# GNN kernel: logit PSUM ordering, stage order of the second attention pass, and the outer residual layernorm

A Trainium2 kernel in raw Bass, reviewed for correctness before it was run.

## The reference

~~~python
import numpy as np
import jax
import jax.numpy as jnp
def _softmax(x, axis=-1):
    return jax.nn.softmax(x, axis=axis)
def _gelu(x):
    return jax.nn.gelu(x, approximate=True)
def _silu(x):
    return jax.nn.silu(x)
def _sigmoid(x):
    return jax.nn.sigmoid(x)
def _layernorm(x, axis=-1, eps=1e-05):
    m = jnp.mean(x, axis=axis, keepdims=True)
    v = jnp.var(x, axis=axis, keepdims=True)
    return (x - m) / jnp.sqrt(v + eps)
def _scatter_add(tgt, idx, src, axis=0):
    return tgt.at[idx].add(src)
def _segment_sum(src, seg, n):
    return jax.ops.segment_sum(src, seg, n)
kernel_name = 'mk_gnn_resnorm_d4_gnn_r8_efe94e'
def setup_inputs(seed: int=0):
    np.random.seed(seed)
    _w = jnp.asarray
    def _rec_inputs():
        import jax
        import jax.numpy as jnp
        _gk = jax.random.key(seed)
        x = -0.0003713 + 1 * jax.random.normal(jax.random.fold_in(_gk, 1), (6250, 128), jnp.float32)
        src = jax.random.randint(jax.random.fold_in(_gk, 2), (200000,), 0, 6250, jnp.int32)
        dst = jnp.minimum((6250 * jax.random.uniform(jax.random.fold_in(_gk, 3), (200000,)) ** 2.0).astype(jnp.int32), 49999)
        _o = jnp.argsort(dst, stable=True)
        src = src[_o]
        dst = dst[_o]
        edge_attr_3 = 0.00011001 + 1.00018 * jax.random.normal(jax.random.fold_in(_gk, 11), (200000, 3), jnp.float32)
        edge_weight = jax.random.uniform(jax.random.fold_in(_gk, 13), (200000,), jnp.float32, 0.0, 0.999999)
        return (x, src, dst, edge_attr_3, edge_weight)
    x, src, dst, edge_attr_3, edge_weight = _rec_inputs()
    def _L0_gnn_setup():
        import jax, jax.numpy as jnp
        import numpy as np
        N_NODES = 12500
        N_CLIQUES = 6250
        N_EDGES = 200000
        D_IN = 128
        D_OUT = 128
        key = jax.random.key(seed)
        k1, k2, k3, k4, k5, k6 = jax.random.split(key, 6)
        x = jax.random.normal(k1, (N_NODES, D_IN), dtype=jnp.float32)
        x_clique = jax.random.normal(k2, (N_CLIQUES, D_IN), dtype=jnp.float32)
        node_idx = jax.random.randint(k3, (N_EDGES,), 0, N_NODES, dtype=jnp.int64)
        clique_idx = jax.random.randint(k4, (N_EDGES,), 0, N_CLIQUES, dtype=jnp.int64)
        node2clique_index = jnp.stack([node_idx, clique_idx], axis=0)
        W = jax.random.normal(k5, (D_OUT, D_IN), dtype=jnp.float32) * (1.0 / np.sqrt(D_IN))
        b = jax.random.normal(k6, (D_OUT,), dtype=jnp.float32) * 0.01
        return {'x': x, 'x_clique': x_clique, 'node2clique_index': node2clique_index, 'W': W, 'b': b}
    _L0_gnn_all = _L0_gnn_setup()
    _L0_gnn_in = {k: v for k, v in _L0_gnn_all.items() if k in ('x_clique', 'W', 'b')}
    del _L0_gnn_all
    def _L1_gnn_setup():
        import jax, jax.numpy as jnp
        import numpy as np
        N = 12500
        E = 400000
        F_IN = 128
        F_OUT = 128
        key = jax.random.key(seed)
        k1, k2, k3, k4 = jax.random.split(key, 4)
        x = jax.random.normal(k1, (N, F_IN), dtype=jnp.float32)
        edge_index = jax.random.randint(k2, (2, E), 0, N, dtype=jnp.int64)
        W = jax.random.normal(k3, (F_IN, F_OUT), dtype=jnp.float32) * 0.05
        b = jax.random.normal(k4, (F_OUT,), dtype=jnp.float32) * 0.05
        return {'x': x, 'edge_index': edge_index, 'W': W, 'b': b}
    _L1_gnn_all = _L1_gnn_setup()
    _L1_gnn_in = {k: v for k, v in _L1_gnn_all.items() if k in ('W', 'b')}
    del _L1_gnn_all
    def _L2_gnn_setup():
        import jax, jax.numpy as jnp
        import numpy as np
        N, E0, F_IN, HEADS, C = (6250, 100000, 128, 4, 32)
        HC = HEADS * C
        NEG_SLOPE = 0.2
        def gatv2_block(x, edge_index, lin_l_w, lin_l_b, lin_r_w, lin_r_b, att, conv_bias, lin_w, lin_b, bn_gamma, bn_beta):
            n = x.shape[0]
            xl = (x @ lin_l_w.T + lin_l_b).reshape(n, HEADS, C)
            xr = (x @ lin_r_w.T + lin_r_b).reshape(n, HEADS, C)
            ar = jnp.arange(n, dtype=edge_index.dtype)
            src = jnp.concatenate([edge_index[0], ar])
            dst = jnp.concatenate([edge_index[1], ar])
            m = jax.nn.leaky_relu(xl[src] + xr[dst], NEG_SLOPE)
            alpha = jnp.sum(m * att, axis=-1)
            amax = jax.ops.segment_max(alpha, dst, num_segments=n)
            ealpha = jnp.exp(alpha - amax[dst])
            denom = jax.ops.segment_sum(ealpha, dst, num_segments=n)
            w = ealpha / (denom[dst] + 1e-16)
            out = jax.ops.segment_sum(xl[src] * w[:, :, None], dst, num_segments=n)
            h = out.reshape(n, HC) + conv_bias
            h = jax.nn.relu(h)
            mu = jnp.mean(h, axis=0)
            var = jnp.mean(jnp.square(h - mu), axis=0)
            h = (h - mu) * jax.lax.rsqrt(var + 1e-05) * bn_gamma + bn_beta
            return h @ lin_w.T + lin_b
        key = jax.random.key(seed)
        ks = jax.random.split(key, 12)
        x = jax.random.normal(ks[0], (N, F_IN), dtype=jnp.float32)
        src = jax.random.randint(ks[1], (E0,), 0, N)
        off = jax.random.randint(ks[2], (E0,), 1, N)
        dst = (src + off) % N
        edge_index = jnp.stack([src, dst]).astype(jnp.int64)
        edge_attr = jax.random.uniform(ks[3], (E0,), dtype=jnp.float32)
        s = 1.0 / np.sqrt(F_IN)
        lin_l_w = jax.random.uniform(ks[4], (HC, F_IN), minval=-s, maxval=s)
        lin_l_b = jnp.zeros((HC,), jnp.float32)
        lin_r_w = jax.random.uniform(ks[5], (HC, F_IN), minval=-s, maxval=s)
        lin_r_b = jnp.zeros((HC,), jnp.float32)
        att = jax.random.normal(ks[6], (1, HEADS, C)) * 0.1
        conv_bias = jnp.zeros((HC,), jnp.float32)
        s2 = 1.0 / np.sqrt(HC)
        lin_w = jax.random.uniform(ks[7], (HC, HC), minval=-s2, maxval=s2)
        lin_b = jax.random.uniform(ks[8], (HC,), minval=-s2, maxval=s2)
        bn_gamma = jnp.ones((HC,), jnp.float32)
        bn_beta = jnp.zeros((HC,), jnp.float32)
        return dict(x=x, edge_index=edge_index, edge_attr=edge_attr, lin_l_w=lin_l_w, lin_l_b=lin_l_b, lin_r_w=lin_r_w, lin_r_b=lin_r_b, att=att, conv_bias=conv_bias, lin_w=lin_w, lin_b=lin_b, bn_gamma=bn_gamma, bn_beta=bn_beta)
    _L2_gnn_all = _L2_gnn_setup()
    _L2_gnn_in = {k: v for k, v in _L2_gnn_all.items() if k in ('lin_l_w', 'lin_l_b', 'lin_r_w', 'lin_r_b', 'att', 'conv_bias', 'lin_w', 'lin_b', 'bn_gamma', 'bn_beta')}
    del _L2_gnn_all
    def _L3_gnn_setup():
        import jax, jax.numpy as jnp
        import numpy as np
        T, D, E, DE = (6250, 128, 200000, 3)
        EPS = 1e-05
        key = jax.random.key(seed)
        ks = jax.random.split(key, 8)
        H = jax.random.normal(ks[0], (T, D), dtype=jnp.float32)
        edge_index = jax.random.randint(ks[1], (2, E), 0, T, dtype=jnp.int64)
        edge_attr = jax.random.normal(ks[2], (E, DE), dtype=jnp.float32)
        s1 = 1.0 / np.sqrt(D + DE)
        s2 = 1.0 / np.sqrt(D)
        W1 = jax.random.uniform(ks[3], (D + DE, D), minval=-s1, maxval=s1, dtype=jnp.float32)
        b1 = jax.random.uniform(ks[4], (D,), minval=-s1, maxval=s1, dtype=jnp.float32)
        W2 = jax.random.uniform(ks[5], (D, D), minval=-s2, maxval=s2, dtype=jnp.float32)
        b2 = jax.random.uniform(ks[6], (D,), minval=-s2, maxval=s2, dtype=jnp.float32)
        gamma = jnp.ones((D,), dtype=jnp.float32)
        beta = jnp.zeros((D,), dtype=jnp.float32)
        return {'H': H, 'edge_index': edge_index, 'edge_attr': edge_attr, 'W1': W1, 'b1': b1, 'W2': W2, 'b2': b2, 'gamma': gamma, 'beta': beta}
    _L3_gnn_all = _L3_gnn_setup()
    _L3_gnn_in = {k: v for k, v in _L3_gnn_all.items() if k in ('W1', 'b1', 'W2', 'b2', 'gamma', 'beta')}
    del _L3_gnn_all
    return {'x': x, 'src': src, 'dst': dst, 'edge_attr_3': edge_attr_3, 'edge_weight': edge_weight, 'L0_gnn_x_clique': _L0_gnn_in['x_clique'], 'L0_gnn_W': _L0_gnn_in['W'], 'L0_gnn_b': _L0_gnn_in['b'], 'L1_gnn_W': _L1_gnn_in['W'], 'L1_gnn_b': _L1_gnn_in['b'], 'L2_gnn_lin_l_w': _L2_gnn_in['lin_l_w'], 'L2_gnn_lin_l_b': _L2_gnn_in['lin_l_b'], 'L2_gnn_lin_r_w': _L2_gnn_in['lin_r_w'], 'L2_gnn_lin_r_b': _L2_gnn_in['lin_r_b'], 'L2_gnn_att': _L2_gnn_in['att'], 'L2_gnn_conv_bias': _L2_gnn_in['conv_bias'], 'L2_gnn_lin_w': _L2_gnn_in['lin_w'], 'L2_gnn_lin_b': _L2_gnn_in['lin_b'], 'L2_gnn_bn_gamma': _L2_gnn_in['bn_gamma'], 'L2_gnn_bn_beta': _L2_gnn_in['bn_beta'], 'L3_gnn_W1': _L3_gnn_in['W1'], 'L3_gnn_b1': _L3_gnn_in['b1'], 'L3_gnn_W2': _L3_gnn_in['W2'], 'L3_gnn_b2': _L3_gnn_in['b2'], 'L3_gnn_gamma': _L3_gnn_in['gamma'], 'L3_gnn_beta': _L3_gnn_in['beta']}
def reference(x, src, dst, edge_attr_3, edge_weight, L0_gnn_x_clique, L0_gnn_W, L0_gnn_b, L1_gnn_W, L1_gnn_b, L2_gnn_lin_l_w, L2_gnn_lin_l_b, L2_gnn_lin_r_w, L2_gnn_lin_r_b, L2_gnn_att, L2_gnn_conv_bias, L2_gnn_lin_w, L2_gnn_lin_b, L2_gnn_bn_gamma, L2_gnn_bn_beta, L3_gnn_W1, L3_gnn_b1, L3_gnn_W2, L3_gnn_b2, L3_gnn_gamma, L3_gnn_beta):
    import jax
    import jax.numpy as jnp
    def _L0_gnn_ref(x, x_clique, node2clique_index, W, b):
        import jax, jax.numpy as jnp
        import numpy as np
        N_NODES = 12500
        N_CLIQUES = 6250
        N_EDGES = 200000
        D_IN = 128
        D_OUT = 128
        node_idx = node2clique_index[0]
        clique_idx = node2clique_index[1]
        n_nodes = x.shape[0]
        gathered = x_clique[clique_idx]
        summed = jax.ops.segment_sum(gathered, node_idx, num_segments=n_nodes)
        count = jax.ops.segment_sum(jnp.ones((gathered.shape[0],), dtype=x_clique.dtype), node_idx, num_segments=n_nodes)
        mean = summed / jnp.maximum(count, 1.0)[:, None]
        out = mean @ W.T + b
        return out
    def _L1_gnn_ref(x, edge_index, W, b):
        import jax, jax.numpy as jnp
        import numpy as np
        N = 12500
        E = 400000
        F_IN = 128
        F_OUT = 128
        num_nodes = x.shape[0]
        loop = jnp.arange(num_nodes, dtype=edge_index.dtype)
        row = jnp.concatenate([edge_index[0], loop])
        col = jnp.concatenate([edge_index[1], loop])
        deg = jax.ops.segment_sum(jnp.ones_like(row, dtype=x.dtype), row, num_segments=num_nodes)
        deg_inv_sqrt = jnp.where(deg > 0, jax.lax.rsqrt(deg), 0.0)
        norm = deg_inv_sqrt[row] * deg_inv_sqrt[col]
        h = x @ W + b
        msgs = h[col] * norm[:, None]
        out = jax.ops.segment_sum(msgs, row, num_segments=num_nodes)
        return out
    def _L2_gnn_ref(x, edge_index, edge_attr, lin_l_w, lin_l_b, lin_r_w, lin_r_b, att, conv_bias, lin_w, lin_b, bn_gamma, bn_beta):
        import jax, jax.numpy as jnp
        import numpy as np
        N, E0, F_IN, HEADS, C = (6250, 100000, 128, 4, 32)
        HC = HEADS * C
        NEG_SLOPE = 0.2
        def gatv2_block(x, edge_index, lin_l_w, lin_l_b, lin_r_w, lin_r_b, att, conv_bias, lin_w, lin_b, bn_gamma, bn_beta):
            n = x.shape[0]
            xl = (x @ lin_l_w.T + lin_l_b).reshape(n, HEADS, C)
            xr = (x @ lin_r_w.T + lin_r_b).reshape(n, HEADS, C)
            ar = jnp.arange(n, dtype=edge_index.dtype)
            src = jnp.concatenate([edge_index[0], ar])
            dst = jnp.concatenate([edge_index[1], ar])
            m = jax.nn.leaky_relu(xl[src] + xr[dst], NEG_SLOPE)
            alpha = jnp.sum(m * att, axis=-1)
            amax = jax.ops.segment_max(alpha, dst, num_segments=n)
            ealpha = jnp.exp(alpha - amax[dst])
            denom = jax.ops.segment_sum(ealpha, dst, num_segments=n)
            w = ealpha / (denom[dst] + 1e-16)
            out = jax.ops.segment_sum(xl[src] * w[:, :, None], dst, num_segments=n)
            h = out.reshape(n, HC) + conv_bias
            h = jax.nn.relu(h)
            mu = jnp.mean(h, axis=0)
            var = jnp.mean(jnp.square(h - mu), axis=0)
            h = (h - mu) * jax.lax.rsqrt(var + 1e-05) * bn_gamma + bn_beta
            return h @ lin_w.T + lin_b
        return gatv2_block(x, edge_index, lin_l_w, lin_l_b, lin_r_w, lin_r_b, att, conv_bias, lin_w, lin_b, bn_gamma, bn_beta)
    def _L3_gnn_ref(H, edge_index, edge_attr, W1, b1, W2, b2, gamma, beta):
        import jax, jax.numpy as jnp
        import numpy as np
        T, D, E, DE = (6250, 128, 200000, 3)
        EPS = 1e-05
        src, dst = (edge_index[0], edge_index[1])
        Hj = H[src]
        feat = jnp.concatenate([Hj, edge_attr], axis=-1)
        h = jax.nn.gelu(feat @ W1 + b1, approximate=False)
        m = h @ W2 + b2
        agg = jax.ops.segment_sum(m, dst, num_segments=H.shape[0])
        x = H + agg
        mu = jnp.mean(x, axis=-1, keepdims=True)
        var = jnp.mean((x - mu) ** 2, axis=-1, keepdims=True)
        return (x - mu) * jax.lax.rsqrt(var + EPS) * gamma + beta
    edge_index = jnp.stack([src, dst])
    x = _layernorm(x + _L0_gnn_ref(x, L0_gnn_x_clique, edge_index, L0_gnn_W, L0_gnn_b), axis=-1)
    x = _layernorm(x + _L1_gnn_ref(x, edge_index, L1_gnn_W, L1_gnn_b), axis=-1)
    x = _layernorm(x + _L2_gnn_ref(x, edge_index, edge_weight, L2_gnn_lin_l_w, L2_gnn_lin_l_b, L2_gnn_lin_r_w, L2_gnn_lin_r_b, L2_gnn_att, L2_gnn_conv_bias, L2_gnn_lin_w, L2_gnn_lin_b, L2_gnn_bn_gamma, L2_gnn_bn_beta), axis=-1)
    x = _layernorm(x + _L3_gnn_ref(x, edge_index, edge_attr_3, L3_gnn_W1, L3_gnn_b1, L3_gnn_W2, L3_gnn_b2, L3_gnn_gamma, L3_gnn_beta), axis=-1)
    return x
_drawn_inputs = setup_inputs
def setup_inputs(seed=0):
    import zlib
    import numpy as np
    out = dict(_drawn_inputs(seed))
    spreads = {'L2_gnn_lin_l_b': (0.0, 0.1),
     'L2_gnn_lin_r_b': (0.0, 0.8),
     'L2_gnn_conv_bias': (0.0, 0.1),
     'L2_gnn_bn_gamma': (1.0, 0.2),
     'L2_gnn_bn_beta': (0.0, 0.1),
     'L3_gnn_gamma': (1.0, 0.2),
     'L3_gnn_beta': (0.0, 0.1)}
    factors = {}
    for name, (base, spread) in spreads.items():
        noise = np.random.default_rng([zlib.crc32(name.encode()), seed]).standard_normal(out[name].shape)
        drawn = base * np.exp(spread * noise) if base else spread * noise
        out[name] = jnp.asarray(drawn.astype(out[name].dtype))
    for name, factor in factors.items():
        out[name] = (out[name] * factor).astype(out[name].dtype)
    return out
~~~

## The kernel before

This version failed with a data race:

~~~text
PsumBankConflict: PSUM bank conflict (core 0): DVE READ(ps) and the earlier Activation READ(ps) both use PSUM bank 4, partitions 0-31, and nothing orders them: the earlier instruction is Activation instruction #3669 and engine DVE is only synchronized with Activation instructions through #3668. Two engines may not access one 2048-byte PSUM bank within the same 32-partition quadrant at the same time, reads included and whether or not their bytes overlap (here partitions 0-127 on Activation and 0-127 on DVE): the bank is one single-ported RAM per partition and the hardware does not arbitrate. On trn2 the NEFF runs to completion and NRT reports TRAINIUM_NC_ERROR_TYPE_PSUM_COLLISION (NRT_EXEC_COMPLETED_WITH_ERR, code 1004), a colliding read can return corrupted data and a colliding Activation or DVE write is mostly dropped; measured for every pairing of a PE write, an Activation read or write and a DVE read or write in one block, clean across quadrants and across banks. Order the two with a semaphore wait, or put them on different banks. (neuron-cc's scheduler fences such pairs, in a pass concourse does not run; Tile serializes the accesses to each PSUM bank.)
Prior Instruction I-2050 : ACT Activation wait:S[l2a_logits_made]>=839 out=[dt.float32@alp_set+6704:[[6720, 128], [1, 8]]] in=[dt.float32@ps_set+2048:[[4096, 128], [1, 8]], 0, 1, 0] func=ActivationFunctionType.Copy  update:S[l2a_logits_kept]++1
[cut]
~~~

Parts that the change does not touch are left out, as marked.

~~~python
from contextlib import ExitStack
import concourse.bass as bass
from concourse import mybir
F32 = mybir.dt.float32
I32 = mybir.dt.int32
ALU = mybir.AluOpType
ACT = mybir.ActivationFunctionType
AX = mybir.AxisListType
ET = mybir.EngineType
P = 128
D = 128
N = 6250
E = 200000
H, C = 4, 32
FULL = N // P
REST = N - FULL * P
NB = 49
NW = NB + 1
NC = 1568
LASTC = E - (P - 1) * NC
PADNODE = NB * P - 1
PAIR = 2 * P
BODY = 8
NP = -(-((P * NC + NB * (PAIR - 1)) // PAIR + 1) // BODY) * BODY
T = 2 * NP
WS, WD = 4, 8
AW = D + H
ONE = D
EPS = 1e-5
LOW = -1e30
RING = 4
CONSTS = 9
FILLS = 6
BIG = max(NB * H * P, NW * AW + NC * (WS + WD))
def gnn_kernel(nc, a, out):
    with ExitStack() as ctx:
        def sb(name, shape, dt=F32):
            return ctx.enter_context(nc.sbuf_tensor(name, shape, dt))
        def sem(name):
            return ctx.enter_context(nc.semaphore(name))
        recs_dram = nc.dram_tensor("recs_dram", [P, T, WS], F32).ap()
        recd_dram = nc.dram_tensor("recd_dram", [P, T, WD], F32).ap()
        tab1 = nc.dram_tensor("tab1", [NW * P, D], F32).ap()
        tab2 = nc.dram_tensor("tab2", [NW * P, D], F32).ap()
        tab3 = nc.dram_tensor("tab3", [NW * P, D], F32).ap()
        rows2 = nc.dram_tensor("rows2", [P, NP, 2 * D], F32).ap()
# ... lines 47 to 65 left out
        FT = T // 10
# ... lines 67 to 106 left out
        ps = ctx.enter_context(nc.psum_tensor("ps", [P, 8, 512], F32))
# ... lines 108 to 170 left out
        c_msg = sem("l3_gelu_made")
        def steps(eng, n, unroll, stages, regs=None):
            def load(first, count, lag_reg=None):
                e, bid_row = regs[0], regs[1]
# ... lines 175 to 250 left out
        def _(sp):
# ... lines 252 to 271 left out
            for u in range(2):
                sp.dma_start(w31b[u * WD + 2:u * WD + 5, u, :], a["L3_gnn_W1"][D:D + 3, :]).then_inc(s_load, 16)
            for h in range(H):
                sp.dma_start(attm[C * h:C * h + C, h:h + 1],
# ... lines 276 to 280 left out
            def stage(order, src, words):
                sp.wait_ge(s_rank, order + 1)
                def move(i, h):
                    if order or later(i, h, 2, 2):
                        sp.wait_ge(s_scat[h], 64 * (order * NC // 8 + i))
                    sp.dma_start(records(h, words), src[:, bass.ds(i * 8 + 4 * h, 4), :]).then_inc(s_stage[h], 16)
                steps(sp, NC // 4, 2, [(0, move)])
            stage(0, recs, WS)
            sp.wait_ge(s_eac, 3)
            stage(1, recd, WD)
            sp.wait_ge(ready["x_zero"], 1)
            sp.dma_start(x[:, 0:FULL, :], a["x"][0:FULL * P, :].rearrange("(w p) f -> p w f", p=P)).then_inc(s_x, 16)
# ... lines 293 to 295 left out
            def stream(pas, dram, words):
                def load(i, k):
                    sp.dma_start(records(k, words), dram[:, bass.ds((i * BODY + 2 * k) * 2, 4), :]).then_inc(pas.rec[k], 16)
                for k in range(4):
                    load(0, k)
                with sp.Fori(1, NP // BODY) as i:
                    for k in range(4):
                        sp.wait_ge(pas.used, i * BODY + 2 * k + 2 - BODY)
                        load(i, k)
            stream(pa0, recs_dram, WS)
            sp.wait_ge(ready["l1_rows"], 1)
            sp.dma_start(ntab(tab1), xr[:]).then_inc(s_tab, 16)
            stream(pa1, recs_dram, WS)
            sp.dma_start(bc[:, 0, :], a["L2_gnn_att"].rearrange("a h c -> (a h c)").partition_broadcast(P)).then_inc(s_vec, 16)
            sp.wait_ge(ready["l2_left"], 1)
            sp.dma_start(ntab(tab2), tmp).then_inc(s_tab, 16)
            def load2(pas, i, k):
                sp.dma_start(records(k, WD), recd_dram[:, bass.ds((i * BODY + 2 * k) * 2, 4), :]).then_inc(pas.rec[k], 16)
            def keep(i, q):
                s = q % RING
# ... lines 316 to 321 left out
            for k in range(4):
                load2(pa2, 0, k)
            last = NP // BODY - 1
            for q in range(BODY):
                keep(0, q)
# ... lines 327 to 339 left out
            for s in range(RING):
                sp.wait_ge(s_kept[s], 16 * NP // RING)
            sp.wait_ge(ready["l2_sums"], 1)
            def again(i, q):
                s = q % RING
                if q % 2 == 0:
                    if later(i, q, BODY, BODY):
                        sp.wait_ge(pb2.oh, i * BODY + q + 2 - BODY)
                    load2(pb2, i, q // 2)
                if later(i, q, BODY, RING):
                    sp.wait_ge(b_msg, i * BODY + q - RING + 1)
                sp.dma_start(g[:, s, :, 0:D], rows2[:, bass.ds(i * BODY + q, 1), :].rearrange("p a (t f) -> p (a t) f", t=2))\
                    .then_inc(pb2.got[s], 16)
            steps(sp, NP, BODY, [(0, again)])
            sp.wait_ge(ready["l2_sums_done"], 1)
            sp.dma_start(tmp, ntab(tab2)).then_inc(s_tab, 16)
            for n, name in enumerate(("L2_gnn_conv_bias", "L2_gnn_bn_gamma")):
                sp.dma_start(bc[:, n, :], a[name].partition_broadcast(P)).then_inc(s_vec, 16)
            sp.wait_ge(ready["l2_conv_bias_used"], 1)
            sp.dma_start(bc[:, 0, :], a["L2_gnn_bn_beta"].partition_broadcast(P)).then_inc(s_vec, 16)
            sp.wait_ge(ready["l3_rows"], 1)
            sp.dma_start(ntab(tab3), xr[:]).then_inc(s_tab, 16)
            sp.dma_start(bc[:, 0, :], a["L3_gnn_b2"].partition_broadcast(P)).then_inc(s_vec, 16)
            sp.dma_start(bc[:, 1, :], a["L3_gnn_gamma"].partition_broadcast(P)).then_inc(s_vec, 16)
            stream(pa3, recd_dram, WD)
            sp.wait_ge(ready["l3_b2_used"], 1)
            sp.dma_start(bc[:, 0, :], a["L3_gnn_beta"].partition_broadcast(P)).then_inc(s_vec, 16)
            sp.wait_ge(ready["out"], 1)
            sp.dma_start(out[0:FULL * P, :].rearrange("(w p) f -> p w f", p=P), x[:, 0:FULL, :]).then_inc(s_done, 16)
# ... lines 369 to 371 left out
        def _(pool):
# ... lines 373 to 387 left out
            gp.memset(g[:, :, :, ONE:ONE + 1], 1.0).then_inc(s_const, 1)
            gp.iota(iotap, [[1, NP]], base=0, channel_multiplier=0, allow_small_or_imprecise_dtypes=True).then_inc(s_const, 1)
            pool.wait_ge(s_const, CONSTS - 2)
            gp.affine_select(out=ident[:], in_=ident[:], compare_op=ALU.not_equal, fill=1.0, base=0,
# ... lines 392 to 394 left out
            def scatter(order, words, dram):
                table = dram.rearrange("p t w -> (p t) w")
                def tiles(i, h):
                    pool.wait_ge(s_stage[h], 16 * (order * NC // 8 + i + 1))
                    pool.sem_inc(s_clear, 1)
                    for t in range(4):
                        r = record(h, t, words)
                        gp.indirect_dma_start(
                            out=table, out_offset=bass.IndirectOffsetOnAxis(ap=r[:, words - 1:words].bitcast(I32), axis=0),
                            in_=r, in_offset=None).then_inc(s_scat[h], 16)
                steps(pool, NC // 4, 2, [(0, tiles)])
            def gathers(pas, words, table, kept=None):
                def pair(i, q):
# ... lines 408 to 410 left out
                    if later(i, q, BODY, RING):
                        pool.wait_ge(pas.used, i * BODY + q - RING + 1)
                        if kept is not None:
                            pool.wait_ge(kept[s], 16 * (i * 2 + q // RING))
                    pool.sem_inc(s_clear, 1)
                    for u in range(2):
                        gp.indirect_dma_start(
                            out=g[:, s, u, 0:D], out_offset=None, in_=table,
                            in_offset=bass.IndirectOffsetOnAxis(
                                ap=record(k, 2 * (q % 2) + u, words)[:, 0:1].bitcast(I32), axis=0)).then_inc(pas.got[s], 16)
                steps(pool, NP, BODY, [(0, pair)])
            pool.wait_ge(s_filled, 320)
            scatter(0, WS, recs_dram)
            scatter(1, WD, recd_dram)
            gathers(pa0, WS, a["L0_gnn_x_clique"])
            pool.wait_ge(s_tab, 16)
            gathers(pa1, WS, tab1)
            pool.wait_ge(s_tab, 32)
            gathers(pa2, WD, tab2, s_kept)
            pool.wait_ge(s_tab, 64)
            gathers(pa3, WD, tab3)
        @block.scalar
        def _(act):
# ... lines 434 to 440 left out
            for k, dst in enumerate((w0t[:], wlrt[:, 0:D], wlrt[:, D:2 * D], lint[:])):
                act.wait_ge(s_wt, k + 1)
                sc.activation(dst, ps[:, k, 0:P], ACT.Copy).then_inc(s_wtc, 1)
            def roots(n):
                act.wait_ge(s_sq, n + 1)
                sc.activation(st[:, 3, :], st[:, 2, :], ACT.Sqrt).then_inc(s_sd, 1)
            roots(0)
            act.wait_ge(ready["l0_mean"], 1)
            project_act(0, acc[:, :, 0:D], act)
            roots(1)
            act.wait_ge(ready["l1_in"], 1)
            project_act(1, x, act)
            roots(2)
            act.wait_ge(ready["l2_in"], 1)
            project_act(2, x, act)
            act.wait_ge(ready["l2_go"], 1)
            def window_w(i, q, w):
                j = i * BODY + q
                if later(i, q, BODY, 2):
                    act.wait_ge(pa2.used, j - 1)
                sc.activation(xb[:, q % 2, :], row(xr, w), ACT.Copy)
                act.wait_ge(s_tr, j + 1)
                sc.activation(oht[:, q % 2, :], ps[:, q % 2, 0:PAIR], ACT.Copy).then_inc(s_trc, 1)
            def summed(i, q):
                j = i * BODY + q
                act.wait_ge(pa2.used, j + 1)
                if later(i, q, BODY, 2):
                    act.wait_ge(s_lr, j - 1)
                sc.activation(zt[:, q % 2, :], ps[:, 2 + q % 2, 0:PAIR], ACT.Copy).then_inc(s_zc, 1)
            def logits(i, q):
                j = i * BODY + q
                act.wait_ge(s_al, j + 1)
                sc.activation(alpha[:, bass.ds(j, 1), :].rearrange("p a c -> p (a c)"),
                              ps[:, 4 + q % 2, 0:2 * H], ACT.Copy).then_inc(s_alc, 1)
            steps(act, NP, BODY, [(0, window_w), (1, summed), (2, logits)], (ET.Activation, bids[32:33, :], 0))
            act.wait_ge(s_rm, 2 * NP)
            for s in range(RING):
                act.wait_ge(s_kept[s], 16 * NP // RING)
            def fixmax(i, q):
                w = i * 2 + q
                if later(i, q, 2, 2):
                    act.wait_ge(s_rt, w - 1)
                sc.activation(rfix[:, q, :], row(rmax, w), ACT.Copy).then_inc(s_rc, 1)
            steps(act, NB - 1, 2, [(0, fixmax)])
            fixmax(NB // 2, 0)
            act.wait_ge(ready["l2_sums"], 1)
# ... lines 487 to 492 left out
            def weights(i, q):
                j = i * BODY + q
                act.wait_ge(b_sub, j + 1)
                if later(i, q, BODY, 2):
                    act.wait_ge(pb2.used, j - 1)
                sc.activation(msg[:, q % 2, :, D:AW], ea8[:, q % 2, :].rearrange("p (t h) -> p t h", t=2),
                              ACT.Exp).then_inc(b_exp, 1)
            steps(act, NP, BODY, [(0, turned), (1, weights)])
            act.wait_ge(ready["l2_sums_done"], 1)
            sc.activation(eself, eself, ACT.Exp).then_inc(s_exs, 1)
            act.wait_ge(s_sq, 4)
            sc.activation(msg[:, 0, 1, 0:D], msg[:, 0, 0, 0:D], ACT.Sqrt).then_inc(s_sd, 1)
            act.wait_ge(ready["l2_norm"], 1)
            project_act(3, tmp, act)
            roots(4)
            act.wait_ge(ready["l3_in"], 1)
            project_act(4, x, act)
            act.wait_ge(ready["l3_rows"], 1)
            def turned3(i, q):
                j = i * BODY + q
                act.wait_ge(c_tr, j + 1)
                if later(i, q, BODY, 2):
                    act.wait_ge(c_z, j - 1)
                sc.activation(zt[0:2 * WD, q % 2, 0:P], ps[0:2 * WD, q % 2, 0:P], ACT.Copy).then_inc(c_trc, 1)
            def gelu(i, q):
                j = i * BODY + q
                act.wait_ge(c_z, j + 1)
                if later(i, q, BODY, 2):
                    act.wait_ge(pa3.used, j - 1)
                sc.activation(msg[:, q % 2, :, 0:D], ps[:, 2 + q % 2, 0:PAIR].rearrange("p (t f) -> p t f", t=2),
                              ACT.Gelu).then_inc(c_msg, 1)
            steps(act, NP, BODY, [(0, turned3), (1, gelu)])
            act.wait_ge(ready["l3_sums"], 1)
            project_act(5, acc[:, :, 0:D], act)
            roots(5)
        @block.tensor
        def _(pe):
            mm = nc.tensor.matmul
            pe.wait_ge(s_load, 19 * 16)
            pe.wait_ge(s_const, CONSTS)
            for k in range(4):
                nc.tensor.transpose(ps[:, k, 0:P], wraw[:, k, :], ident[:]).then_inc(s_wt, 1)
            for order in range(2):
                pe.wait_ge(s_cnt, order + 1)
                if order:
                    pe.wait_ge(s_cmpr, 1)
                mm(ps[:, 4, 0:NB], ltri, cnt[:, 0:NB], start=True, stop=True)
                mm(ps[:, 5, 0:NB], ones[:], cnt[:, 0:NB], start=True, stop=True).then_inc(s_pre, 1)
                pe.wait_ge(s_cum, order + 1)
                mm(ps[0:NB, 6, 0:1], st[0:1, 2, 0:NB], ones[0:1, 0:1], start=True, stop=True).then_inc(s_pre, 1)
                pe.wait_ge(s_cmp, order + 1)
                for n in range(2):
                    last = mm(ps[0:1, 4 + n, 0:NP // 2], ones[0:NB - 1, 0:1], mask[0:NB - 1, n * NP // 2:(n + 1) * NP // 2],
                              start=True, stop=True)
                last.then_inc(s_cmpd, 1)
            def plain_pass(pas):
                def sums(i, q):
                    j = i * BODY + q
                    pe.wait_ge(pas.oh, j + 1)
                    pe.wait_ge(pas.got[q % RING], 32 * (i * 2 + q // RING + 1))
                    if later(i, q, BODY, 2):
                        pe.wait_ge(pas.acc, j - 1)
                    for u in range(2):
                        last = mm(ps[:, 6 + q % 2, 0:D + 1], oh[:, q % 2, u, :], g[:, q % RING, u, 0:D + 1],
                                  start=(u == 0), stop=(u == 1))
                    last.then_inc(pas.used, 1)
                steps(pe, NP, BODY, [(0, sums)])
            plain_pass(pa0)
            pe.wait_ge(s_wtc, 4)
# ... lines 562 to 575 left out
            def add(i, q):
# ... lines 577 to 581 left out
                for u in range(2):
                    z = ps[:, 2 + q % 2, u * P:u * P + P]
                    mm(z, xb[:, q % 2, :], oht[:, q % 2, u * P:u * P + P], start=True, stop=False)
                    last = mm(z, g[:, q % RING, u, 0:D], ident[:], start=False, stop=True)
                last.then_inc(pa2.used, 1)
            def logit(i, q):
                j = i * BODY + q
                pe.wait_ge(s_lr, j + 1)
                if later(i, q, BODY, 2):
                    pe.wait_ge(s_alc, j - 1)
                    pe.wait_ge(s_rm, 2 * (j - 1))
                for u in range(2):
                    last = mm(ps[:, 4 + q % 2, u * H:u * H + H], lt[:, q % 2, u * P:u * P + P], attm[:],
                              start=True, stop=True)
                last.then_inc(s_al, 1)
            steps(pe, NP, BODY, [(0, turn), (1, add), (2, logit)])
            def turnmax(i, q):
                w = i * 2 + q
# ... lines 600 to 603 left out
                    last = nc.tensor.transpose(ps[:, q, h * P:h * P + P], rfix[:, q, h * P:h * P + P], ident[:])
                last.then_inc(s_rt, 1)
            steps(pe, NB - 1, 2, [(0, turnmax)])
            turnmax(NB // 2, 0)
            pe.wait_ge(ready["l2_sums"], 1)
            def turn_b(i, q):
                j = i * BODY + q
                pe.wait_ge(pb2.oh, j + 1)
                if later(i, q, BODY, 2):
                    pe.wait_ge(b_trc, j - 1)
                for u in range(2):
                    last = nc.tensor.transpose(ps[:, q % 2, u * P:u * P + P], oh[:, q % 2, u, :], ident[:])
                last.then_inc(b_tr, 1)
            def shift_w(i, q, w):
                j = i * BODY + q
                pe.wait_ge(b_trc, j + 1)
                if later(i, q, BODY, 2):
                    pe.wait_ge(b_sub, j - 1)
                for u in range(2):
                    last = mm(ps[:, 4 + q % 2, u * H:u * H + H], oht[:, q % 2, u * P:u * P + P],
                              amax[:, bass.ds(w * H, H)], start=True, stop=True)
                last.then_inc(b_sh, 1)
            def sums_b(i, q):
                j = i * BODY + q
                pe.wait_ge(b_msg, j + 1)
                if later(i, q, BODY, 2):
                    pe.wait_ge(pb2.acc, j - 1)
                for u in range(2):
                    last = mm(ps[:, 6 + q % 2, 0:AW], oh[:, q % 2, u, :], msg[:, q % 2, u, :], start=(u == 0), stop=(u == 1))
                last.then_inc(pb2.used, 1)
            steps(pe, NP, BODY, [(0, turn_b), (1, shift_w), (2, sums_b)], (ET.PE, bids[32:33, :], 1))
            for n, t in enumerate((tmp, xr)):
                pe.wait_ge(s_bng, n + 1)
                for w in range(FULL + 1):
                    k = P if w < FULL else REST
                    last = mm(ps[:, 4 + n, 0:D], ones[0:k, :], t[0:k, w, :], start=(w == 0), stop=(w == FULL))
                last.then_inc(s_bn, 1)
            project_pe(3, lint, D, 4, pe)
            project_pe(4, w31, D, 5, pe)
            pe.wait_ge(ready["l3_rows"], 1)
            def turn_c(i, q):
                j = i * BODY + q
                if q % 2 == 0:
                    pe.wait_ge(pa3.rec[q // 2], 16 * (i + 1))
                if later(i, q, BODY, 2):
                    pe.wait_ge(c_trc, j - 1)
                nc.tensor.transpose(ps[0:2 * WD, q % 2, 0:P],
                                    rec[:, q // 2, 2 * (q % 2):2 * (q % 2) + 2, :].rearrange("p t w -> p (t w)"),
                                    ident[:]).then_inc(c_tr, 1)
            def hidden(i, q):
                j = i * BODY + q
                pe.wait_ge(c_trc, j + 1)
                pe.wait_ge(pa3.got[q % RING], 32 * (i * 2 + q // RING + 1))
                if later(i, q, BODY, 2):
                    pe.wait_ge(c_msg, j - 1)
                mm(ps[:, 2 + q % 2, 0:PAIR], zt[0:2 * WD, q % 2, 0:P], w31b[:].rearrange("p u f -> p (u f)"),
                   start=True, stop=False)
                mm(ps[:, 2 + q % 2, 0:PAIR], ident[:], g[:, q % RING, :, 0:D], start=False, stop=True).then_inc(c_z, 1)
            def sums_c(i, q):
                j = i * BODY + q
                pe.wait_ge(c_msg, j + 1)
# ... lines 665 to 667 left out
                for u in range(2):
                    last = mm(ps[:, 6 + q % 2, 0:D + 1], oh[:, q % 2, u, :], msg[:, q % 2, u, 0:D + 1],
                              start=(u == 0), stop=(u == 1))
                last.then_inc(pa3.used, 1)
            steps(pe, NP, BODY, [(0, turn_c), (1, hidden), (2, sums_c)])
            project_pe(5, w32, D, None, pe)
        @block.vector
        def _(dve):
# ... lines 676 to 681 left out
            def sort(order, by, other, recx, words):
# ... lines 683 to 691 left out
                dve.wait_ge(s_pre, 2 * order + 1)
                sti = st[:, 0, 0:NB].bitcast(I32)
                link(v.tensor_scalar(sti, ps[:, 5, 0:NB], float(PAIR - 1), None, ALU.add))
                link(v.tensor_scalar(sti, sti, 8, None, ALU.logical_shift_right))
                link(v.tensor_copy(st[:, 1, 0:NB], sti))
                link(v.tensor_tensor_scan(st[:, 2, 0:NB], ones[:, 0:NB], st[:, 1, 0:NB], 0.0, ALU.mult, ALU.add))
                v.tensor_tensor(st[:, 1, 0:NB], st[:, 2, 0:NB], st[:, 1, 0:NB], ALU.subtract).then_inc(s_cum, 1)
                dve.wait_ge(s_cum, order + 1)
                link(v.scalar_tensor_tensor(st[:, 3, 0:NB], st[:, 1, 0:NB], float(PAIR), ps[:, 4, 0:NB], ALU.mult, ALU.add))
                dve.wait_ge(s_pre, 2 * order + 2)
                v.tensor_scalar(mask[0:NB - 1, 0:NP], iotap[0:NB - 1, :], ps[0:NB - 1, 6, 0:1], None, ALU.is_ge).then_inc(s_cmp, 1)
                dve.wait_ge(s_cmpd, order + 1)
                for n in range(2):
                    last = v.tensor_copy(bids[32 * order:32 * order + 1, n * NP // 2:(n + 1) * NP // 2], ps[0:1, 4 + n, 0:NP // 2])
                last.then_inc(s_cmpr, 1)
                link(v.memset(pos, 0.0))
                for b in range(NB):
                    link(v.tensor_scalar(mask, key, float(b), None, ALU.is_equal))
                    link(v.tensor_tensor_scan(scan, mask, mask, st[:, 3, b:b + 1], ALU.add, ALU.max))
                    link(v.copy_predicated(pos, maski, scan))
                link(v.tensor_scalar(scani, pos, -1.0, None, ALU.add))
# ... lines 713 to 723 left out
            sort(0, srci, dsti, recs, WS)
            sort(1, dsti, srci, recd, WD)
            dve.wait_ge(s_eac, 3)
            dve.wait_ge(s_filled, 320)
            v.memset(x[:], 0.0).then_inc(ready["x_zero"], 1)
            v.memset(acc, 0.0)
            link(v.memset(st[:], 0.0))
            def onehots(pas, words, free):
                def onehot(i, q):
                    if q % 2 == 0:
# ... lines 734 to 741 left out
            def adds(pas, width):
                def add_w(i, q, w):
                    j = i * BODY + q
                    dve.wait_ge(pas.used, j + 1)
                    if later(i, q, BODY, 1):
                        dve.wait_ge(pas.acc, j)
# ... lines 748 to 750 left out
            def plain_pass(pas, words, order, lag):
                free = lambda n: dve.wait_ge(pas.used, n)
                steps(dve, NP, BODY, [(0, onehots(pas, words, free)), (lag, adds(pas, D + 1))],
                      (ET.DVE, bids[32 * order:32 * order + 1, :], lag))
                dve.wait_ge(pas.acc, NP)
            wide = [P, NW, D]
            by_window = lambda t: t.unsqueeze(2).to_broadcast(wide)
            by_feature = lambda t: t.unsqueeze(1).to_broadcast(wide)
            sd = [0]
            def rooted():
                sd[0] += 1
                dve.wait_ge(s_sd, sd[0])
            def layernorm():
                link(v.tensor_reduce(st[:, 0, :], x[:], AX.X, ALU.add))
                link(v.tensor_scalar(st[:, 1, :], st[:, 0, :], -1.0 / D, None, ALU.mult))
                link(v.tensor_tensor(x[:], x[:], by_window(st[:, 1, :]), ALU.add))
                link(v.tensor_tensor(tmp, x[:], x[:], ALU.mult))
                link(v.tensor_reduce(st[:, 0, :], tmp, AX.X, ALU.add))
                v.tensor_scalar(st[:, 2, :], st[:, 0, :], 1.0 / D, EPS, ALU.mult, ALU.add).then_inc(s_sq, 1)
                rooted()
                link(v.reciprocal(st[:, 1, :], st[:, 3, :]))
                link(v.tensor_tensor(x[:], x[:], by_window(st[:, 1, :]), ALU.mult))
            plain_pass(pa0, WS, 0, 1)
            column = acc[:, :, ONE:ONE + 1].rearrange("p w a -> p (w a)")
            link(v.tensor_scalar(st[:, 0, :], column, 1.0, None, ALU.max))
            v.tensor_scalar(st[:, 2, :], column, 1.0, None, ALU.add).then_inc(s_sq, 1)
            link(v.reciprocal(st[:, 1, :], st[:, 0, :]))
            v.tensor_tensor(acc[:, :, 0:D], acc[:, :, 0:D], by_window(st[:, 1, :]), ALU.mult).then_inc(ready["l0_mean"], 1)
            rooted()
            link(v.reciprocal(dinv[:], st[:, 3, :]))
            project_dve(0, [tmp], dve)
            dve.wait_ge(s_pe, NW)
            dve.wait_ge(s_x, 32)
            link(v.tensor_tensor(x[:], x[:], tmp, ALU.add))
            layernorm()
            v.memset(acc, 0.0).then_inc(ready["l1_in"], 1)
            project_dve(1, [xr], dve)
# ... lines 788 to 792 left out
            link(v.tensor_tensor(acc[:, :, 0:D], acc[:, :, 0:D], by_window(dinv[:]), ALU.mult))
            link(v.tensor_tensor(x[:], x[:], acc[:, :, 0:D], ALU.add))
            layernorm()
            v.memset(st[:, 0, :], 0.0).then_inc(ready["l2_in"], 1)
            project_dve(2, [tmp, xr], dve)
            dve.wait_ge(s_pe, 3 * NW)
            v.tensor_tensor(zself, tmp, xr[:], ALU.add).then_inc(ready["l2_left"], 1)
            dve.wait_ge(ready["l2_left"], 1)
            link(v.scalar_tensor_tensor(zself, zself, 0.2, zself, ALU.mult, ALU.max))
            dve.wait_ge(s_vec, 16)
            link(v.tensor_tensor(zself, zself, by_feature(bc[:, 0, :]), ALU.mult))
            link(v.tensor_reduce(aself[:], big[:, 0:NW * D].rearrange("p (h c) -> p h c", c=C), AX.X, ALU.add))
            v.memset(rmax, LOW).then_inc(ready["l2_go"], 1)
            dve.wait_ge(ready["l2_go"], 1)
            def leaky(i, q):
                j = i * BODY + q
                dve.wait_ge(s_zc, j + 1)
                if later(i, q, BODY, 2):
                    dve.wait_ge(s_al, j - 1)
                v.scalar_tensor_tensor(lt[:, q % 2, :], zt[:, q % 2, :], 0.2, zt[:, q % 2, :], ALU.mult, ALU.max)\
                    .then_inc(s_lr, 1)
            def maxima_w(i, q, w):
                j = i * BODY + q
                if later(i, q, BODY, 1):
                    dve.wait_ge(s_rm, 2 * j)
                for u in range(2):
                    last = v.tensor_scalar(pen[:, u, :], iota[:], record(q // 2, 2 * (q % 2) + u, WD)[:, 1:2], LOW,
                                           ALU.not_equal, ALU.mult)
                last.then_inc(s_pen, 1)
                dve.wait_ge(s_pen, j + 1)
                dve.wait_ge(s_al, j + 1)
                for u in range(2):
                    if u:
                        dve.wait_ge(s_rm, 2 * j + 1)
                    for h in range(H):
                        r = row(rmax, w)[:, h * P:h * P + P]
                        last = v.scalar_tensor_tensor(r, pen[:, u, :], ps[:, 4 + q % 2, u * H + h:u * H + h + 1], r,
                                                      ALU.add, ALU.max)
                    last.then_inc(s_rm, 1)
            steps(dve, NP, BODY, [(0, onehots(pa2, WD, lambda n: dve.wait_ge(s_tr, n))), (1, leaky), (3, maxima_w)],
                  (ET.DVE, bids[32:33, :], 3))
            def reduce(i, q):
                w = i * 2 + q
                dve.wait_ge(s_rt, w + 1)
                v.tensor_reduce(amax[:, bass.ds(w * H, H)], ps[:, q, :].rearrange("p (h e) -> p h e", h=H), AX.X, ALU.max)\
                    .then_inc(s_rr, 1)
            link(v.memset(amax[:], LOW))
            steps(dve, NB - 1, 2, [(0, reduce)])
            reduce(NB // 2, 0)
            dve.wait_ge(s_rr, NB)
            v.tensor_tensor(amax[:], amax[:], aself[:], ALU.max)
            v.memset(acc, 0.0).then_inc(ready["l2_sums"], 1)
            dve.wait_ge(ready["l2_sums"], 1)
            def shifted(i, q):
                j = i * BODY + q
                dve.wait_ge(b_sh, j + 1)
                if later(i, q, BODY, 2):
                    dve.wait_ge(b_exp, j - 1)
                v.tensor_tensor(ea8[:, q % 2, :], alpha[:, bass.ds(j, 1), :].rearrange("p a c -> p (a c)"),
                                ps[:, 4 + q % 2, 0:2 * H], ALU.subtract).then_inc(b_dif, 1)
                dve.wait_ge(b_dif, j + 1)
                v.tensor_scalar(ea8[:, q % 2, :], ea8[:, q % 2, :], 0.0, None, ALU.min).then_inc(b_sub, 1)
            def messages(i, q):
                j = i * BODY + q
                dve.wait_ge(b_exp, j + 1)
                dve.wait_ge(pb2.got[q % RING], 16 * (i * 2 + q // RING + 1))
                for u in range(2):
                    last = v.tensor_tensor(msg[:, q % 2, u, 0:D].rearrange("p (h c) -> p h c", h=H),
                                           g[:, q % RING, u, 0:D].rearrange("p (h c) -> p h c", h=H),
                                           msg[:, q % 2, u, D:AW].unsqueeze(2).to_broadcast([P, H, C]), ALU.mult)
                last.then_inc(b_msg, 1)
            steps(dve, NP, BODY, [(0, onehots(pb2, WD, lambda n: dve.wait_ge(pb2.used, n))), (1, shifted), (2, messages),
                                  (3, adds(pb2, AW))], (ET.DVE, bids[32:33, :], 3))
            dve.wait_ge(pb2.acc, NP)
            v.tensor_tensor(eself, aself[:], amax[:], ALU.subtract).then_inc(ready["l2_sums_done"], 1)
            heads = lambda t: t.rearrange("p w (h c) -> p (w h) c", c=C)
            by_head = lambda t: t.unsqueeze(2).to_broadcast([P, NW * H, C])
            dve.wait_ge(s_exs, 1)
            dve.wait_ge(s_tab, 48)
            link(v.tensor_tensor(heads(tmp), heads(tmp), by_head(eself), ALU.mult))
            link(v.tensor_tensor(tmp, tmp, acc[:, :, 0:D], ALU.add))
            e3 = eself.rearrange("p (w h) -> p w h", h=H)
            link(v.tensor_tensor(e3, e3, acc[:, :, D:AW], ALU.add))
            link(v.tensor_scalar(eself, eself, 1e-16, None, ALU.add))
            link(v.reciprocal(eself, eself))
            link(v.tensor_tensor(heads(tmp), heads(tmp), by_head(eself), ALU.mult))
            dve.wait_ge(s_vec, 48)
            v.tensor_tensor(tmp, tmp, by_feature(bc[:, 0, :]), ALU.add).then_inc(ready["l2_conv_bias_used"], 1)
            dve.wait_ge(ready["l2_conv_bias_used"], 1)
            v.tensor_scalar(tmp, tmp, 0.0, None, ALU.max).then_inc(s_bng, 1)
            dve.wait_ge(s_bn, 1)
            mean, var, root = msg[:, 1, 0, 0:D], msg[:, 0, 0, 0:D], msg[:, 0, 1, 0:D]
            link(v.tensor_scalar(mean, ps[:, 4, 0:D], 1.0 / N, None, ALU.mult))
            link(v.tensor_tensor(tmp, tmp, by_feature(mean), ALU.subtract))
            v.tensor_tensor(xr[:], tmp, tmp, ALU.mult).then_inc(s_bng, 1)
            dve.wait_ge(s_bn, 2)
            v.tensor_scalar(var, ps[:, 5, 0:D], 1.0 / N, EPS, ALU.mult, ALU.add).then_inc(s_sq, 1)
            rooted()
            link(v.reciprocal(var, root))
            link(v.tensor_tensor(var, var, bc[:, 1, :], ALU.mult))
            link(v.tensor_tensor(tmp, tmp, by_feature(var), ALU.mult))
            dve.wait_ge(s_vec, 64)
            v.tensor_tensor(tmp, tmp, by_feature(bc[:, 0, :]), ALU.add).then_inc(ready["l2_norm"], 1)
            project_dve(3, [xr], dve)
            dve.wait_ge(s_pe, 4 * NW)
            link(v.tensor_tensor(x[:], x[:], xr[:], ALU.add))
            layernorm()
            v.memset(acc, 0.0)
            v.memset(msg[:, :, :, ONE:ONE + 1], 1.0).then_inc(ready["l3_in"], 1)
            project_dve(4, [xr], dve)
            dve.wait_ge(s_pe, 5 * NW)
            dve.wait_ge(ready["l3_in"], 1)
            v.memset(st[:, 0, :], 0.0).then_inc(ready["l3_rows"], 1)
            plain_pass(pa3, WD, 1, 3)
            v.memset(st[:, 0, :], 0.0).then_inc(ready["l3_sums"], 1)
            project_dve(5, [tmp], dve)
            dve.wait_ge(s_pe, 6 * NW)
            dve.wait_ge(s_vec, 96)
            link(v.tensor_copy(st[:, 1, :], column))
            v.tensor_tensor(x[:], x[:], tmp, ALU.add)
            link(v.tensor_tensor(xr[:], by_window(st[:, 1, :]), by_feature(bc[:, 0, :]), ALU.mult))
            v.tensor_tensor(x[:], x[:], xr[:], ALU.add).then_inc(ready["l3_b2_used"], 1)
            dve.wait_ge(ready["l3_b2_used"], 1)
            layernorm()
            link(v.tensor_tensor(x[:], x[:], by_feature(bc[:, 1, :]), ALU.mult))
            dve.wait_ge(s_vec, 112)
            v.tensor_tensor(x[:], x[:], by_feature(bc[:, 0, :]), ALU.add).then_inc(ready["out"], 1)
_INS = ["x", "src", "dst", "edge_attr_3", "L0_gnn_x_clique", "L0_gnn_W", "L0_gnn_b", "L1_gnn_W", "L1_gnn_b",
        "L2_gnn_lin_l_w", "L2_gnn_lin_l_b", "L2_gnn_lin_r_w", "L2_gnn_lin_r_b", "L2_gnn_att", "L2_gnn_conv_bias",
        "L2_gnn_lin_w", "L2_gnn_lin_b", "L2_gnn_bn_gamma", "L2_gnn_bn_beta", "L3_gnn_W1", "L3_gnn_b1", "L3_gnn_W2",
        "L3_gnn_b2", "L3_gnn_gamma", "L3_gnn_beta"]
def kernel(**inputs):
    import numpy as _np
    import concourse.bacc as _bacc
    from concourse import mybir as _mybir
    from concourse.bass_utils import run_bass_kernel_spmd as _run
    nc = _bacc.Bacc("TRN2", target_bir_lowering=False, num_devices=1)
    arrays, args = {}, {}
    for name in _INS:
        arr = _np.ascontiguousarray(inputs[name])
        arrays[f"in_{name}"] = arr
        args[name] = nc.dram_tensor(f"in_{name}", arr.shape, _mybir.dt.from_np(arr.dtype), kind="ExternalInput").ap()
    out = nc.dram_tensor("out_0", (N, D), F32, kind="ExternalOutput").ap()
    gnn_kernel(nc, args, out)
    r = _run(nc, [arrays], core_ids=[0])
    return r.results[0]["out_0"]
~~~

## The change

The edit makes the maxima stage on VectorE wait until ScalarE has copied the logits out of the shared PSUM bank, so the two reads of that bank are ordered. It puts the message sums first on TensorE, and the messages first on VectorE, in each tick of the second attention pass, so that a one-hot buffer is released before the next one-hot waits for it. It also completes the last layer: the input of layer 3 is saved in `zself`, added to that layer's normalised output, and normalised once more, with a seventh square root on ScalarE.

~~~diff
--- before.py
+++ after.py
@@ -524,8 +524,9 @@
             steps(act, NP, BODY, [(0, turned3), (1, gelu)])
             act.wait_ge(ready["l3_sums"], 1)
             project_act(5, acc[:, :, 0:D], act)
             roots(5)
+            roots(6)
         @block.tensor
         def _(pe):
             mm = nc.tensor.matmul
             pe.wait_ge(s_load, 19 * 16)
@@ -630,9 +631,9 @@
                     pe.wait_ge(pb2.acc, j - 1)
                 for u in range(2):
                     last = mm(ps[:, 6 + q % 2, 0:AW], oh[:, q % 2, u, :], msg[:, q % 2, u, :], start=(u == 0), stop=(u == 1))
                 last.then_inc(pb2.used, 1)
-            steps(pe, NP, BODY, [(0, turn_b), (1, shift_w), (2, sums_b)], (ET.PE, bids[32:33, :], 1))
+            steps(pe, NP, BODY, [(2, sums_b), (0, turn_b), (1, shift_w)], (ET.PE, bids[32:33, :], 1))
             for n, t in enumerate((tmp, xr)):
                 pe.wait_ge(s_bng, n + 1)
                 for w in range(FULL + 1):
                     k = P if w < FULL else REST
@@ -819,9 +820,9 @@
                     last = v.tensor_scalar(pen[:, u, :], iota[:], record(q // 2, 2 * (q % 2) + u, WD)[:, 1:2], LOW,
                                            ALU.not_equal, ALU.mult)
                 last.then_inc(s_pen, 1)
                 dve.wait_ge(s_pen, j + 1)
-                dve.wait_ge(s_al, j + 1)
+                dve.wait_ge(s_alc, j + 1)
                 for u in range(2):
                     if u:
                         dve.wait_ge(s_rm, 2 * j + 1)
                     for h in range(H):
@@ -860,9 +861,9 @@
                     last = v.tensor_tensor(msg[:, q % 2, u, 0:D].rearrange("p (h c) -> p h c", h=H),
                                            g[:, q % RING, u, 0:D].rearrange("p (h c) -> p h c", h=H),
                                            msg[:, q % 2, u, D:AW].unsqueeze(2).to_broadcast([P, H, C]), ALU.mult)
                 last.then_inc(b_msg, 1)
-            steps(dve, NP, BODY, [(0, onehots(pb2, WD, lambda n: dve.wait_ge(pb2.used, n))), (1, shifted), (2, messages),
+            steps(dve, NP, BODY, [(2, messages), (0, onehots(pb2, WD, lambda n: dve.wait_ge(pb2.used, n))), (1, shifted),
                                   (3, adds(pb2, AW))], (ET.DVE, bids[32:33, :], 3))
             dve.wait_ge(pb2.acc, NP)
             v.tensor_tensor(eself, aself[:], amax[:], ALU.subtract).then_inc(ready["l2_sums_done"], 1)
             heads = lambda t: t.rearrange("p w (h c) -> p (w h) c", c=C)
@@ -908,16 +909,20 @@
             project_dve(5, [tmp], dve)
             dve.wait_ge(s_pe, 6 * NW)
             dve.wait_ge(s_vec, 96)
             link(v.tensor_copy(st[:, 1, :], column))
+            link(v.tensor_copy(zself, x[:]))
             v.tensor_tensor(x[:], x[:], tmp, ALU.add)
             link(v.tensor_tensor(xr[:], by_window(st[:, 1, :]), by_feature(bc[:, 0, :]), ALU.mult))
             v.tensor_tensor(x[:], x[:], xr[:], ALU.add).then_inc(ready["l3_b2_used"], 1)
             dve.wait_ge(ready["l3_b2_used"], 1)
             layernorm()
             link(v.tensor_tensor(x[:], x[:], by_feature(bc[:, 1, :]), ALU.mult))
             dve.wait_ge(s_vec, 112)
-            v.tensor_tensor(x[:], x[:], by_feature(bc[:, 0, :]), ALU.add).then_inc(ready["out"], 1)
+            link(v.tensor_tensor(x[:], x[:], by_feature(bc[:, 0, :]), ALU.add))
+            link(v.tensor_tensor(x[:], x[:], zself, ALU.add))
+            layernorm()
+            v.memset(st[:, 0, :], 0.0).then_inc(ready["out"], 1)
 _INS = ["x", "src", "dst", "edge_attr_3", "L0_gnn_x_clique", "L0_gnn_W", "L0_gnn_b", "L1_gnn_W", "L1_gnn_b",
         "L2_gnn_lin_l_w", "L2_gnn_lin_l_b", "L2_gnn_lin_r_w", "L2_gnn_lin_r_b", "L2_gnn_att", "L2_gnn_conv_bias",
         "L2_gnn_lin_w", "L2_gnn_lin_b", "L2_gnn_bn_gamma", "L2_gnn_bn_beta", "L3_gnn_W1", "L3_gnn_b1", "L3_gnn_W2",
         "L3_gnn_b2", "L3_gnn_gamma", "L3_gnn_beta"]
~~~

## The check

The check is the build for the chip, then a run in the instruction-level simulator with its race detector on. The run must end, and the outputs must be finite and agree with the reference within bounds. The ways it can end:

A. it passes
B. a data race: two accesses to the same memory (SBUF, PSUM or DRAM) that nothing orders, a PSUM bank conflict among them
C. a semaphore race: a wait that different increments can meet, or an increment or clear that is not ordered with a wait and can change what the wait sees
D. deadlock or hang: instructions wait on each other for ever, whether the build finds the cycle, the simulator stops, or the run times out
E. NaN or inf turns up in an output or on the way
F. wrong values: finite, but they differ from the reference by more than the check allows
G. a read of memory that was never written or still holds another tile's data, or an access out of bounds
H. the build refuses the kernel: no space, an operand or instruction that the hardware rules do not allow, or a check of the builder such as low-precision accumulation
I. the chip stops the program with an error

## The review, before the run

**Logit banks 4 and 5.** NP is 840, so the reported wait of 839 belongs to pair 838.
- In steady state `leaky(t-1)` waits on `s_zc`, which already places VectorE after `logits(t-3)`. At ticks 841 and 842 there is no `leaky`, so pairs 838 and 839 had no such order.
- `dve.wait_ge(s_alc, j + 1)` now gives it for every pair. The PE write was already ordered, because ScalarE waits on `s_al` before it increments `s_alc`.
- Reuse is closed: `logit(j)` waits for `s_alc >= j-1` and `s_rm >= 2(j-1)`, and `s_rm` rises by two per pair.
- No cycle: `maxima_w(t-3)` needs ScalarE's tick t-1. That tick needs `turn(t-1)`, `add(t-2)` and `logit(t-3)`, all reachable from VectorE's tick t-1.

**Second attention pass, liveness.** `onehot(t)` waits for `pb2.used`, taken as t-1 for the two-deep `oh`, so it needs `sums_b(t-2)`. That needs `messages(t-2)`. With the old order both engines blocked ahead of the stage that would release them. In the new order:
- VectorE runs `messages(t-2)`, which needs `weights(t-2)` from ScalarE's tick t-1 and `shifted(t-2)` from VectorE's tick t-1.
- TensorE then runs `sums_b(t-2)`, which also needs `pb2.acc >= t-3`, given by the add of tick t-1.
- `onehot(t)`, `turn_b(t)`, `shift_w(t-1)` and `shifted(t-1)` follow. `shift_w(t-1)` needs `turned(t-1)`, done in ScalarE's tick t-1.
- SP's `again(j)` waits for `b_msg >= j-3` and, on even pairs, `pb2.oh >= j-6`. Both are met early enough.
- The drain ticks 840 to 842 also close.

**Second attention pass, PSUM and buffers.**
- Banks 0/1: PE waits for `b_trc`, ScalarE for `b_tr`.
- Banks 4/5: PE waits for `b_sub`, which follows the PSUM read.
- Banks 6/7: PE waits for `pb2.acc`.
- `msg`: `weights(j)` waits for `pb2.used >= j-1`, and `messages(j)` inherits that through `b_exp`.
- `g`: reloaded only after `b_msg`, and `got[s]` never has two transfers in flight.

**Window maxima, batch norm and layer 3.** The window maxima are chained through `s_rc`, `s_rt` and `s_rr`, with 49 windows each. The batch norm uses banks 4 and 5 after `s_bng`. In layer 3, `turn_c` does not need a one-hot, so the order of `plain_pass(pa3, WD, 1, 3)` has no cycle. Banks 0 to 3 are guarded by `c_trc` and `c_msg`.

**Tail.**
- `zself` lies in `big[:, 0:NW * D]` and overlaps `acc`. The count column is copied to `st[:, 1, :]` and linked before `zself` is written.
- ScalarE's reads of `acc` should be complete by the 6·NW wait.
- `x` still holds the layer input at the copy. The arithmetic then matches inner norm, gamma, beta, residual and outer norm.
- `s_sq` reaches 7 and `roots(6)` waits for 7. `s_sd` and the `rooted()` count are both 7.
- `layernorm()` ends in a linked write, so the memset that signals `ready["out"]` comes after `x`.
- `s_vec` totals 16, 48, 64, 96 and 112 match the loads. Epsilon keeps the padding rows finite.

**Least trust.**
- The body of `steps` is not shown. The TensorE list now ends in lag 1 while its deepest lag is 2. If the drain length came from the last entry instead of the maximum, VectorE would wait for `pb2.used` for ever.
- Layer 3 transposes all eight record words. Words 5 and 6 must have been initialised, because a zero weight does not remove a NaN.
- Everything after the first attention pass is new ground, since the last run stopped there. The PSUM page says hardware does not arbitrate bank collisions, so each bank above was checked by quadrant and by wait.

Chances: A 0.63, B 0.08, C 0.03, D 0.08, E 0.05, F 0.08, G 0.03, H 0.01, I 0.01.

Forecast: A

## The result

The version passed the check.

## Why

**Logit banks 4 and 5.** The earlier run decides this place.
- NP is 840: 213199 // 256 is 832, plus one is 833, rounded up to a multiple of 8. The quoted Activation instruction waits for 839 and writes `alp_set+6704`. At eight values per pair that is pair 838, read from bank 4.
- In tick t, VectorE runs `leaky(t-1)` before `maxima_w(t-3)`. `dve.wait_ge(s_zc, j + 1)` in `leaky` waits for `summed(t-1)`, which follows `logits(t-3)` on ScalarE. The order of the two PSUM reads was therefore a side effect.
- In tick 841 no `leaky` is left. VectorE's last such wait is for `summed(839)`, which stands just before `logits(838)` on ScalarE. This fits "only synchronized with Activation instructions through #3668" against #3669.
- `dve.wait_ge(s_alc, j + 1)` names ScalarE's read itself and holds in every tick. The matmul write stays ordered, because `logits` waits on `s_al` before it raises `s_alc`. `logit` reuses a bank only after `s_alc` and `s_rm`.

**Second attention pass.** The earlier run failed before this loop, so its old order was not run. The one-hot's wait is left out. With the two-deep `oh` it should be `pb2.used >= j-1`.
- In the old order of tick 2, `onehot(2)` stood before `messages(0)` on VectorE, and `turn_b(2)` stood before `sums_b(0)` on TensorE. `onehot(2)` would wait for `sums_b(0)`, which waits for `messages(0)`, which stood behind the waiter.
- Moving only the VectorE stage would still fail. `turn_b(2)` waits for `onehot(2)`, and `sums_b(0)` stood behind `turn_b(2)`. Both moves are needed (not run).
- In the new order `messages(0)` needs `weights(0)`, `shifted(0)`, `shift_w(0)` and `turned(0)`, all from ticks 0 and 1. `sums_b(0)` follows, and then `onehot(2)` may write.
- The TensorE list now ends with lag 1. The run ended, so the drain reached lag 2. Otherwise `dve.wait_ge(pb2.acc, NP)` could not be met.

**Last layer.** The reference normalises inside layer 3, adds the layer input and normalises again.
- `link(v.tensor_copy(zself, x[:]))` saves the input before `x` changes. The count column goes to `st[:, 1, :]` one line earlier. If `zself` shares `big` with `acc`, the other order would destroy the counts and give wrong values (not run).
- The second norm needs a seventh root. `s_sq` is raised by the degree, five calls of `layernorm()` and the batch norm: seven. `roots(6)` waits for 7, and `rooted()` is called seven times. Without `roots(6)`, VectorE would wait on `s_sd` for ever (not run).
- `ready["out"]` is now raised by a memset after the linked end of `layernorm()`. Left on the beta add, it would let the output DMA read `x` during the last norm (not run).

**Not settled.** The place of `acc` and the bodies of `steps` and the projection helpers are left out. The pass shows that they work together. It does not show the numeric margin.

## On a chip

The pass leaves the accuracy of the ScalarE functions on silicon open. The Trainium skill, page "ScalarE: Activation LUTs", says that Sqrt has a loose generation budget and that Gelu is a table fit, and nothing shown says how closely the simulator follows those tables. No chip run is shown.

## The review in hindsight

The review was right. The deciding step for the bank conflict was to ask what ordered the pair before: "At ticks 841 and 842 there is no `leaky`, so pairs 838 and 839 had no such order." That explains why the report names pair 838 and shows that the new wait does not depend on a stage that drains early.

For the second attention pass it followed `onehot(t)`, `sums_b(t-2)` and `messages(t-2)` across both engines, and did not treat the reordering as cosmetic. It also counted `s_sq` and `s_sd` to seven.

Two statements are firmer than the shown lines. That `zself` "overlaps `acc`" is an inference: the reduce into `aself` shows `zself` in `big`, but the place of `acc` is left out. "The drain ticks 840 to 842 also close" is given without the steps. Neither changed the forecast, and the drain length of `steps` was rightly listed among the least trusted points.

## What to carry to other kernels

In a software-pipelined loop, check each ordering again in the drain ticks: an order that comes only from another stage's wait can be gone once that stage has run out of trips, as the earlier run showed for pair 838. Two engines that both read one PSUM bank in the same 32-partition quadrant need an order as much as a writer and a reader do, as the Trainium skill says on the page "PSUM — Partial Sum Buffer". When a failure stopped a run early, trace the code behind that point as untested.
